# A change to a kernel

A Trainium2 kernel in raw Bass. Each change is traced through the code before it is run; then its result is given, and at the end why.

## The inputs

From the reference program:

~~~python
kernel_name = 'mk_seq_preln_d1_jaxref_r8_15c86d'
~~~

The reference program's inputs, by name, type and shape:

~~~text
L0_attn_x: float32 [32, 256, 128]
L0_attn_W_hg: float32 [384, 128]
L0_attn_b_hg: float32 [384]
L0_attn_W_out: float32 [128, 192]
L0_attn_b_out: float32 [128]
L0_attn_h0: float32 [192]
L0_ffn_ln1_g: float32 [128]
L0_ffn_ln1_b: float32 [128]
L0_ffn_ln2_g: float32 [128]
L0_ffn_ln2_b: float32 [128]
L0_ffn_Wq: float32 [128, 128]
L0_ffn_Wk: float32 [128, 128]
L0_ffn_Wv: float32 [128, 128]
L0_ffn_Wo: float32 [128, 128]
L0_ffn_Wg: float32 [128, 8]
L0_ffn_W1: float32 [8, 128, 512]
L0_ffn_b1: float32 [8, 512]
L0_ffn_W2: float32 [8, 512, 128]
L0_ffn_b2: float32 [8, 128]
~~~

## The kernel

This version passes the check below. Parts that the changes do not touch are left out, as marked.

~~~python
from contextlib import ExitStack
import numpy as np
import concourse.bass as bass
from concourse import mybir
ALU = mybir.AluOpType
ACT = mybir.ActivationFunctionType
AX = mybir.AxisListType
F32 = mybir.dt.float32
F16 = mybir.dt.float16
I32 = mybir.dt.int32
U32 = mybir.dt.uint32
P = 128
D = 128
NB, SL = 32, 256
T = NB * SL
NT = T // P
NG = NT // 4
NO = NT // 8
# ... lines 19 to 29 left out
OCT0 = [q // 4 for q in SEQ0]
# ... lines 31 to 33 left out
NBLK = BLK0[-1]
HN, HBLK = TILE0[1], BLK0[1]
# ... lines 36 to 42 left out
def constants():
# ... lines 44 to 47 left out
    blocks = np.arange(NBLK, dtype=np.float32)[None]
    edge = np.zeros((4, 4, 2, SL), np.float16)
    edge[:, :, 1, :] = MUL
    return c, edge.reshape(4, -1), blocks
def layer_kernel(nc, x, w_hg, b_hg, w_out, b_out, h0, g1, be1, g2, be2, wq, wk, wv, wo, wg, w1, b1,
# ... lines 53 to 57 left out
    hl_dram = nc.dram_tensor("qk_parts", (NB, P, 4, SL), F16, kind="Internal").ap()
    ctx = ExitStack()
    with ctx:
# ... lines 61 to 64 left out
        bank = [ctx.enter_context(nc.psum_tensor(f"bank{k}", [P, 512], F32)) for k in range(8)]
# ... lines 66 to 100 left out
        arena = sb("arena", [P, 8640])
# ... lines 102 to 113 left out
        w3h, w3l = (view(3 * D, F16).rearrange("p (a d) -> p a d", a=3) for _ in range(2))
# ... lines 115 to 122 left out
        ot = [view(NCH * 512).rearrange("p (c t) -> p c t", c=NCH) for _ in range(2)]
        zero = view(512)
        at[0] = 0
        hl = [view(2 * 4 * SL, F16).rearrange("p (b c t) -> p b c t", b=2, c=4) for _ in range(2)]
        htg = [view(2 * 512, F16).rearrange("p (c t) -> p c t", c=2) for _ in range(2)]
        at[0] = 0
        PT = [view(512) for _ in range(8)]
        CT = view(512).rearrange("p (a t) -> p a t", a=2)
        nmax = [view(2 * H).rearrange("p (t h) -> p t h", t=2) for _ in range(2)]
        nmt = [view(SL, F16)[0:H, :] for _ in range(2)]
# ... lines 133 to 138 left out
        MT_last = [view(512) for _ in range(2)]
        at[0] = 5472
        MT = view(512)
        lgs = [view(HN * NE) for _ in range(2)]
        key, oh1, oh2, l2, cum = (view(HN * NE) for _ in range(5))
        by_token = [view(HN) for _ in range(9)]
        w_2, dif = by_token[5:7]
        tot, off, nblk, endb = (view(NE) for _ in range(4))
# ... lines 147 to 154 left out
        XT = [view(2 * BS, F16).rearrange("p (c t) -> p c t", c=2) for _ in range(4)]
        G32 = [view(FC * BS) for _ in range(2)]
        GH, GL = ([QK[s][:, 2 * k:2 * k + 2, :, :].rearrange("p a b t -> p (a b t)") for s in range(4)]
                  for k in range(2))
        YB = [view(2 * D).rearrange("p (h d) -> p h d", h=2) for _ in range(2)]
        at[0] = 0
        gat = [Z, MH]
        ob = [view(4 * D).rearrange("p (n d) -> p n d", n=4) for _ in range(2)]
# ... lines 163 to 171 left out
        x_in = [sem(f"x_in{k}") for k in range(NO)]
# ... lines 173 to 214 left out
        hi_ready = sem("hi_ready")
        lo_ready = sem("lo_ready")
        v3_ready = sem("v3_ready")
        hl_out = [sem(f"hl_out{k}") for k in range(2)]
# ... lines 219 to 225 left out
        st_done = sem("st_done")
        exp_done = sem("exp_done")
# ... lines 228 to 246 left out
        cnt_read = sem("cnt_read")
# ... lines 248 to 253 left out
        lg_done = sem("lg_done")
# ... lines 255 to 259 left out
        tab_ready = sem("tab_ready")
# ... lines 261 to 283 left out
        LAST = NO - 1
# ... lines 285 to 299 left out
        def blocks(eng, first, body, second_part=None):
            for b in range(first, 4):
                body(b, b % 4)
            cut = HBLK // 4 - 2
            for r0, r1 in ((1, cut), (cut, NBLK // 4 - 2)) if second_part else ((1, NBLK // 4 - 2),):
                if second_part and r0 == cut:
                    second_part()
                with eng.Fori(r0, r1) as r:
                    for q in range(4):
                        body(4 * r + q, q)
            for b in range(NBLK - 8, NBLK):
                body(b, b % 4)
        def exists(b):
            return not isinstance(b, int) or 0 <= b < NBLK
        block = ctx.enter_context(nc.Block())
        @block.sync
        def _(sp):
            def load_x(j):
                sp.dma_start(octet(X, j), x_tok[:, 8 * j:8 * j + 8, :]).then_inc(x_in[j], 16)
            def par(dst, src):
                sp.dma_start(dst, src, allow_slow_non_contiguous=True).then_inc(params_in, 16)
            def per_channel(h, col, src):
                for c, lo, hi, u, at_ in ((0, 0, 64, 0, 0), (1, 64, 96, 0, 0), (1, 0, 32, 1, 32), (2, 32, 96, 1, 0)):
                    par(col[64 * h + at_:64 * h + at_ + hi - lo, :, c:c + 1], src[lo:hi, u::2])
            def more(dst, src):
                sp.dma_start(dst, src).then_inc(more_in, 16)
            load_x(0)
            sp.dma_start(cst[:, :], const).then_inc(const_in, 16)
            load_x(1)
            sp.dma_start(whg_in, w_hg).then_inc(hg_in, 16)
            load_x(2)
            load_x(3)
            for k, src in enumerate((wq, wk, wv)):
                sp.dma_start(w3_in[:, k, :], src).then_inc(qkv_in, 16)
            load_x(4)
            load_x(5)
            sp.wait_ge(preset, 2)
            for r in range(4):
                sp.dma_start(bo32[32 * r:32 * r + 1, :], b_out).then_inc(bout_in, 16)
            load_x(6)
            load_x(7)
            for h in range(2):
                par(wout[64 * h:64 * h + 64, :, :], w_out.rearrange("(c r) d -> r c d", r=HK))
                per_channel(h, bhg, b_hg)
                per_channel(h, h0s[:, :].rearrange("p (a c) -> p a c", a=1), h0)
            for k, src in enumerate((g1, be1, g2, be2)):
                par(aff[:, k:k + 1], src)
            par(wos[:, :], wo)
            par(wgs[:, :], wg)
            more(blkn[:, :], const_blk)
            more(b1s[:, :], b1)
            for r in (0, 32):
                more(b2in[r:r + 1, :, :], b2.rearrange("(a e) d -> a e d", a=1))
            sp.wait_ge(x_in[NO - 1], 16)
            sp.wait_ge(zero_ready, 1)
            rows = NBLK * BS // P
            xz = xs.rearrange("(p r) d -> p (r d)", r=rows)
            for k in range(rows * D // 512):
                sp.dma_start(xz[:, 1024 * k:1024 * k + 1024], zero.bitcast(F16)).then_inc(rows_clear, 16)
# ... lines 359 to 369 stand in the diff
                if n >= 4:
                    sp.wait_ge(st_done, 16 * (n - 4) + 16)
                else:
                    sp.wait_ge(edge_in, 64)
# ... lines 374 to 385 stand in the diff
                e = k % NE
                if k < NE:
                    sp.dma_start(wst[k % 2][:, :], w1[e]).then_inc(wst_in[k % 2], 16)
                else:
                    sp.dma_start(wst[k % 2][:, :].rearrange("p (c f) -> p c f", c=FC),
                                 w2[e].rearrange("(c f) d -> f c d", f=P)).then_inc(wst_in[k % 2], 16)
            load_max(0)
            for n in range(1, NB):
                if n + 2 < NB:
                    load_qk(n + 2)
                load_max(n)
                if n < 2 * NE:
                    load_weight(n - 1)
                if n == 2 * NE - 1:
                    load_weight(n)
            def store_block(b, s):
                sp.wait_ge(yb_ready, b + 1)
                sp.dma_start(ys[bass.ds(b * BS, BS), :].rearrange("(h p) d -> p h d", p=P), YB[s])\
                  .then_inc(yb_out[s], 16)
            def load_block(b, q):
                sp.dma_start_transpose(XT[q], xs[bass.ds(b * BS, BS), :]).then_inc(xt_in[q], 16)
            def blocks_io(b, q):
                if exists(b + 7):
# ... lines 409 to 415 stand in the diff
                    sp.wait_ge(up_done, b - 3)
                load_block(b, b % 4)
            blocks(sp, 0, blocks_io, second_part=lambda: sp.wait_ge(scattered[1], 32 * (NT - HN)))
            for i in range(NG):
                sp.wait_ge(comb, i + 1)
                sp.dma_start(out_tok[:, 4 * i:4 * i + 4, :], ob[i % 2]).then_inc(o_out[i % 2], 16)
            for s in range(2):
                sp.wait_ge(o_out[s], 16 * NG // 2)
        @block.gpsimd
        def _(pool):
            nc.gpsimd.memset(mhalf[:, :, :], -0.5).then_inc(preset, 1)
            def power(j, ready, done, n):
                pool.wait_ge(ready, j + 1)
                nc.gpsimd.tensor_tensor(rr[j % 2][:, 0:n, :], vv[j % 2][:, 0:n, :], mhalf[:, 0:n, :], ALU.pow)\
                    .then_inc(done, 1)
            def scaled(dst, src, j, n, t):
                return nc.gpsimd.tensor_scalar(dst, src, rr[j % 2][:, n, t:t + 1], nmr[j % 2][:, n, t:t + 1],
                                               ALU.mult, ALU.add)
            def power1(j):
                if j >= 2:
                    pool.wait_ge(xh1a, j - 1)
                    pool.wait_ge(xh1p, j - 1)
                power(j, norm1, rs1, 1)
            def normed1(j):
                pool.wait_ge(nmr1, j + 1)
                if j >= 2:
                    pool.wait_ge(tp1, j - 1)
                for t in range(4, 8):
                    last = scaled(xh[j % 2][:, t, :], X[:, 8 * j + t, :], j, 0, t)
                last.then_inc(xh1p, 1)
            nc.gpsimd.memset(bo32, 0.0).then_inc(preset, 1)
            nc.gpsimd.memset(zero, 0.0).then_inc(zero_ready, 1)
            nc.gpsimd.memset(bo16[:, :, :], 0.0).then_inc(preset, 1)
            nc.gpsimd.memset(ones16[:, :], 1.0).then_inc(preset, 1)
            for s in range(2):
                nc.gpsimd.memset(VA[s][:, :, :], 0.0).then_inc(pool_own, 1)
            nc.gpsimd.memset(ones[:, :], 1.0).then_inc(ones_ready, 1)
            for s in range(2):
                nc.gpsimd.memset(QK[s][:, :, :, :].rearrange("p g c t -> p (g c t)"), 0.0).then_inc(qk_zero, 1)
            pool.wait_ge(pool_own, 2)
            for s in range(2):
                for gg in range(2):
                    nc.gpsimd.memset(VA[s][:, :, 48 * gg + DH:48 * gg + DH + 1], 1.0).then_inc(preset, 1)
            pool.wait_ge(preset, 8)
            power1(0)
            for j in range(NO):
                if j + 1 < NO:
                    power1(j + 1)
                normed1(j)
                if j == 2:
                    pool.wait_ge(hg_in, 16)
                    nc.gpsimd.tensor_copy(whg[:, 0, :], whg_in).then_inc(whg_ready, 1)
# ... lines 468 to 495 left out
            nc.gpsimd.tensor_copy(w3h[:, :, :], w3[:, :, :]).then_inc(w3_ready, 1)
            pool.wait_ge(w3_ready, 1)
            nc.gpsimd.tensor_tensor(w3l[:, :, :], w3[:, :, :], w3h[:, :, :], ALU.subtract).then_inc(w3_ready, 1)
# ... lines 499 to 514 left out
            for j in range(NO):
                normed3(2 * j)
                normed3(2 * j + 1)
                if j + 1 < NO:
# ... lines 519 to 588 left out
                pool.wait_ge(xh5, 2 * j + 2)
                nc.gpsimd.tensor_copy(octet(MHL, j)[:, :, 0:D], xh[j % 2][:, :, :]).then_inc(hi5_ready, 1)
            def lo5(j):
                pool.wait_ge(hi5_ready, j + 1)
                nc.gpsimd.tensor_tensor(octet(MHL, j)[:, :, D:2 * D], xh[j % 2][:, :, :], octet(MHL, j)[:, :, 0:D],
                                        ALU.subtract).then_inc(mh_ready, 1)
            def base(j):
                nc.gpsimd.tensor_tensor(octet(X, j), octet(X, j), octet(Z, j), ALU.add).then_inc(base_ready, 1)
            def scatter(n, k):
                pool.indirect_dma_start(xs, bass.IndirectOffsetOnAxis(idx[:, k, n:n + 1], 0),
                                        MHL[:, n, :], None).then_inc(scattered[n // HN], 16)
            def scatter_step(i):
                return 16 * (ROUTE0 + 4) + i * 12 // 5
            sent = [0]
            def scatter_due(before):
                i = sent[0]
                if i < 2 * HN and scatter_step(i) < before:
                    if i == 0:
                        pool.wait_ge(mh_ready, OCT0[1])
                        pool.wait_ge(idx_ready, 1)
                    pool.wait_ge(st_done, min(scatter_step(i), 16 * NB - 1) + 1)
                    scatter(i // 2, i % 2)
                    sent[0] += 1
                    return True
                return False
            for b in range(2, NB + 1):
                if b < NB:
                    expand(b)
                if b - 2 < 2 * NE:
                    split_weight(b - 2)
                j, phase = divmod(b - 6, 4)
                due = 16 * b + 5
                if 0 <= j < LAST and phase == 0:
                    moments5(j)
                    scatter_due(due)
                    normed5(j, 0)
                    scatter_due(due)
                    normed5(j, 1)
                if 0 <= j < LAST and phase == 1:
                    hi5(j)
                    scatter_due(due)
                    lo5(j)
                if 0 <= j < OCT0[1] and phase == 2:
                    base(j)
                while scatter_due(due):
                    pass
            for _ in range(5):
                scatter_due(32 * NB)
            pool.wait_ge(norm_last, 1)
            nc.gpsimd.tensor_tensor(rr[1][:, 0, :], vv[1][:, 0, :], mhalf[:, 0, :], ALU.pow).then_inc(rs_last, 1)
            for _ in range(4):
                scatter_due(32 * NB)
# ... lines 641 to 648 stand in the diff
                for k in range(2):
                    ahead = 2 * (n - HN) + k - 8
# ... lines 651 to 656 stand in the diff
            for part in range(2):
                for s in range(2):
                    pool.wait_ge(yb_out[s], 8 * BLK0[part + 1])
                for n in range(TILE0[part], TILE0[part + 1]):
                    done = gat_in[1 + (n - HN) // 4 if part else 0]
                    for k in range(2):
                        if part == 0:
                            pool.wait_ge(down_done, HBLK + (2 * n + k) * (HBLK - 2) // (2 * HN) + 1)
                        pool.indirect_dma_start(gat[k][:, n, :], None, ys[0:BS * BLK0[part + 1], :],
                                                bass.IndirectOffsetOnAxis(idx[:, k, n:n + 1], 0))\
                            .then_inc(done, 16)
        @block.scalar
        def _(act):
            def copy(dst, src):
                return nc.scalar.activation(dst, src, ACT.Copy)
            def normed1(j):
                act.wait_ge(nmr1, j + 1)
                if j >= 2:
                    act.wait_ge(tp1, j - 1)
                for t in range(4):
                    last = nc.scalar.activation(xh[j % 2][:, t, :], X[:, 8 * j + t, :], ACT.Identity,
                                                bias=nmr[j % 2][:, 0, t:t + 1], scale=rr[j % 2][:, 0, t:t + 1])
                last.then_inc(xh1a, 1)
            def hi1(j):
                act.wait_ge(tp1, j + 1)
                for h in range(2):
                    last = copy(HTS[:, 0, 1024 * j + 512 * h:1024 * j + 512 * h + 512], bank[4 + 2 * (j % 2) + h][:, :])
                last.then_inc(xt_hi, 1)
            act.wait_ge(zero_ready, 1)
            for s in range(2, 4):
                qk = QK[s][:, :, :, :].rearrange("p g c t -> p (g c t)")
                for k in range(4):
                    last = copy(qk[:, 512 * k:512 * k + 512], zero)
                last.then_inc(qk_zero, 1)
            for j in range(NO):
                normed1(j)
                if j >= 1:
                    hi1(j - 1)
            hi1(NO - 1)
            act.wait_ge(b3_done, 1)
            copy(bqkv[:, :], bank[3][:, 0:3]).then_inc(b3_ready, 1)
            act.wait_ge(bias_ready, 1)
            nc.scalar.activation(h0g[:, :], h0s[:, :], ACT.Sigmoid).then_inc(h0_sig, 1)
            def gates(u):
                s, c, k = u % 3, u % NCH, u % 2
                H_, G_ = bank[2 * k][:, :], bank[2 * k + 1][:, :]
                if u >= 3:
                    act.wait_ge(scan_done, 2 * (u - 2))
                act.wait_ge(hg_done, 2 * u + 1)
                nc.scalar.activation(sh[s], H_, ACT.Sigmoid, bias=bhg[:, 0, c:c + 1]).then_inc(sig_h, 1)
                act.wait_ge(hg_done, 2 * u + 2)
                nc.scalar.activation(zg[s], G_, ACT.Sigmoid, bias=bhg[:, 1, c:c + 1])
                nc.scalar.activation(ag[s], G_, ACT.Sigmoid, bias=bh2[:, 1, c:c + 1], scale=-1.0).then_inc(sig_g, 1)
            for u in range(NCH * NO):
# ... lines 711 to 716 left out
                    last = nc.scalar.activation(Z[:, 4 * i + t, :], X[:, 4 * i + t, :], ACT.Identity,
                                                bias=nmr[j % 2][:, 0, k:k + 1], scale=rr[j % 2][:, 0, k:k + 1])
                last.then_inc(z_act, 1)
            def hi3(i):
                act.wait_ge(tp3, i + 1)
                if i >= 2:
                    act.wait_ge(qkv_done, i - 1)
                copy(htg[i % 2][:, 0, :], bank[6 + i % 2][:, :]).then_inc(ht_hi, 1)
            def parts3(i):
                s = i % 2
                act.wait_ge(qkv_done, i + 1)
                if i >= 2:
                    act.wait_ge(hl_out[s], 16 * (i // 2))
                for c in range(2):
                    last = nc.scalar.activation(hl[s][:, :, 2 * c, :],
                                                bank[3 * s + c][:, :].rearrange("p (b t) -> p b t", b=2),
                                                ACT.Identity, bias=bqkv[:, c:c + 1])
                last.then_inc(hi_ready, 1)
                copy(V32[:, 4 * i:4 * i + 4, :], bank[3 * s + 2][:, :].rearrange("p (n d) -> p n d", d=D))\
                    .then_inc(v3_ready, 1)
            for i in range(NG + 1):
                if i < NG:
                    zed(i)
                    hi3(i)
                if i >= 1:
                    parts3(i - 1)
            def exp_step(t):
                act.wait_ge(st_done, t + 1)
                if t >= 8:
                    act.wait_ge(pv_done, t // 4 - 1)
                nc.scalar.activation(PT[t % 8], bank[3 + t % 2][:, :], ACT.Exp, scale=DH ** -0.5)\
                    .then_inc(exp_done, 1)
            def max_evac(n):
                act.wait_ge(nmt_done, n + 1)
                if n >= 2:
                    act.wait_ge(nmt_in[(n - 2) % 4], 16 * ((n - 2) // 4 + 1))
                nc.scalar.activation(nmt[n % 2], bank[7][0:H, 0:SL], ACT.Copy, scale=1.0 / MUL)\
                    .then_inc(nmt_ready, 1)
            def ctx_evac(b):
                act.wait_ge(pv_done, 4 * b + 4)
                if b:
                    act.wait_ge(ctt_done, b)
                copy(CT, bank[5][:, :].rearrange("p (a t) -> p a t", a=2)).then_inc(ct_ready, 1)
            def cnt_evac(b):
                act.wait_ge(cnt_done, b + 1)
                nc.scalar.activation(CNT, bank[6][:, 0:SL], ACT.Identity, bias=bqkv[:, 2:3]).then_inc(cnt_ready, 1)
            def mt_evac(k):
                act.wait_ge(tp5, k + 1)
                if k:
                    act.wait_ge(lg_done, k)
                nc.scalar.activation(MT, bank[6][:, :], ACT.Identity, bias=aff[:, 3:4], scale=aff[:, 2:3])\
                    .then_inc(mt_ready, 1)
            def exp_gate(part):
                act.wait_ge(dif_ready, part + 1)
                n = TILE0[part + 1] - TILE0[part]
                nc.scalar.activation(w_2[:, 0:n], dif[:, 0:n], ACT.Exp).then_inc(exp6, 1)
            max_evac(0)
            for b in range(NB + 1):
                for c in range(16):
                    if b < NB:
                        exp_step(16 * b + c)
                    if c == 0 and group_at(b - 7) is not None:
                        mt_evac(group_at(b - 7))
                    if c == 2 and b == ROUTE0 + 2:
                        exp_gate(0)
                    if b > 0 and c == 3:
                        ctx_evac(b - 1)
                    if b + 1 < NB and c == 9:
                        max_evac(b + 1)
                    if b > 0 and c == 10:
                        cnt_evac(b - 1)
            act.wait_ge(nmr5, 1)
            act.wait_ge(tp5, 2 * LAST - 2)
            act.wait_ge(mh_ready, LAST - 1)
            for t in range(4):
                last = nc.scalar.activation(xh[LAST % 2][:, t, :], Z[:, 8 * LAST + t, :], ACT.Identity,
                                            bias=nmr[1][:, 0, t:t + 1], scale=rr[1][:, 0, t:t + 1])
            last.then_inc(xh5a, 1)
            for g in range(2):
                act.wait_ge(tp5, 2 * LAST + g + 1)
                nc.scalar.activation(MT_last[g], bank[g][:, :], ACT.Identity, bias=aff[:, 3:4], scale=aff[:, 2:3])\
                    .then_inc(mt_ready, 1)
            act.wait_ge(xh5a, 1)
# ... lines 800 to 806 stand in the diff
                used(act, gl_ready, b - 1)
                for c in range(FC):
                    last = nc.scalar.activation(G32[s][:, BS * c:BS * c + BS],
                                                bank[2 + 2 * s + c // 2][:, BS * (c % 2):BS * (c % 2) + BS],
                                                ACT.Gelu_apprx_tanh, bias=b1s[:, bass.ds(e * FC + c, 1)])
                last.then_inc(gelu_done, 1)
# ... lines 813 to 819 stand in the diff
            count = [0]
            def own(ins):
                ins.then_inc(dve_own, 1)
                count[0] += 1
            def settled():
                dve.wait_ge(dve_own, count[0])
            def stats(j, buf):
                for t in range(8):
                    last = V.bn_stats(mom[:, t, :], buf[:, 8 * j + t, :])
                own(last)
                settled()
            def moments(j, done, second=False):
                s = j % 2
                V.tensor_tensor(ssum[:, :], mom[:, :, 1], mom[:, :, 4], ALU.add)
                V.tensor_tensor(sdif[:, :], mom[:, :, 1], mom[:, :, 4], ALU.subtract)
                own(V.tensor_tensor(sm2[:, :], mom[:, :, 2], mom[:, :, 5], ALU.add))
                settled()
                V.tensor_scalar(mean[s][:, :], ssum[:, :], 0.5, None, ALU.mult)
                own(V.scalar_tensor_tensor(sq[:, :], sdif[:, :], D / 4.0, sdif[:, :], ALU.mult, ALU.mult))
                settled()
                own(V.tensor_tensor(sq[:, :], sm2[:, :], sq[:, :], ALU.add))
                settled()
                if second:
                    V.tensor_scalar(vv[s][:, 1, :], sq[:, :], (1.0 + EPS) / D, EPS * EPS, ALU.mult, ALU.add)
                V.tensor_scalar(vv[s][:, 0, :], sq[:, :], 1.0 / D, EPS, ALU.mult, ALU.add).then_inc(done, 1)
            def offsets(j, rs, done, n=1):
                s = j % 2
                dve.wait_ge(rs, j + 1)
                for r in range(n):
                    last = V.scalar_tensor_tensor(nmr[s][:, r, :], mean[s][:, :], -1.0, rr[s][:, r, :],
                                                  ALU.mult, ALU.mult)
                last.then_inc(done, 1)
            def moments1(j):
                dve.wait_ge(x_in[j], 16)
                stats(j, X)
                moments(j, norm1)
            def lo1(j):
                dve.wait_ge(xt_hi, j + 1)
                for h in range(2):
                    t = slice(1024 * j + 512 * h, 1024 * j + 512 * h + 512)
                    last = V.scalar_tensor_tensor(HTS[:, 1, t], HTS[:, 0, t], -1.0, bank[4 + 2 * (j % 2) + h][:, :],
                                                  ALU.mult, ALU.add)
                last.then_inc(xt_lo, 1)
            moments1(0)
            moments1(1)
            for j in range(NO):
                offsets(j, rs1, nmr1)
                if j >= 2:
                    lo1(j - 2)
                if j + 2 < NO:
                    moments1(j + 2)
                if j == NO - 2:
# ... lines 872 to 874 left out
            lo1(NO - 2)
            lo1(NO - 1)
# ... lines 877 to 906 left out
            for u in range(NCH * NO):
                product(u)
                if u + 1 < NCH * NO:
# ... lines 910 to 913 left out
            add_y(NO - 1)
            def lo3(i):
                dve.wait_ge(ht_hi, i + 1)
                V.scalar_tensor_tensor(htg[i % 2][:, 1, :], htg[i % 2][:, 0, :], -1.0, bank[6 + i % 2][:, :],
                                       ALU.mult, ALU.add).then_inc(ht_lo, 1)
            def parts3(i):
                s = i % 2
                dve.wait_ge(hi_ready, i + 1)
                for c in range(2):
                    last = V.scalar_tensor_tensor(hl[s][:, :, 2 * c + 1, :],
                                                  bank[3 * s + c][:, :].rearrange("p (b t) -> p b t", b=2),
                                                  bqkv[:, c:c + 1], hl[s][:, :, 2 * c, :], ALU.add, ALU.subtract)
                last.then_inc(lo_ready, 1)
# ... lines 927 to 931 left out
            for j in range(NO):
# ... lines 933 to 937 left out
                if j + 1 < NO:
# ... lines 939 to 944 left out
            lo3(NG - 1)
            parts3(NG - 2)
            parts3(NG - 1)
# ... lines 948 to 982 left out
            def read_logits(k):
                dve.wait_ge(lg_done, k + 1)
                part, g = divmod(k, 2 * OCT0[1])
# ... lines 986 to 994 left out
            def route(part):
# ... lines 996 to 1004 left out
                if not part:
                    dve.wait_ge(lg_read, 2 * OCT0[1])
# ... lines 1007 to 1033 left out
                V.tensor_copy(cnts, sums).then_inc(cnt_read, 1)
                dve.wait_ge(cnt_read, part + 1)
# ... lines 1036 to 1067 left out
                V.tensor_scalar(blke[:, of_blocks], blkf[:, 0:nb], float(NE - 1), None, ALU.min).then_inc(tab_ready, 1)
# ... lines 1069 to 1075 left out
                for done in (idx_ready, tab_ready, route_done):
# ... lines 1077 to 1081 left out
            for b in range(NB + 1):
                for c in range(16):
# ... lines 1084 to 1087 left out
                    if c == 5 and 2 <= b < 2 + NE:
                        if group_at(b - 7) is not None:
                            dve.wait_ge(lg_done, group_at(b - 7) + 1)
# ... lines 1091 to 1099 left out
            for _ in first_route:
# ... lines 1101 to 1115 left out
            dve.wait_ge(lg_done, 2 * NO)
            step(V.tensor_copy(lgs[1][:, NE * (HN - 8):NE * HN], bank[2][:, 0:8 * NE]))
            dve.wait_ge(lg_read, 2 * LAST)
            for _ in route(1):
# ... lines 1120 to 1130 left out
            def experts(b, q):
# ... lines 1132 to 1135 left out
            blocks(dve, -2, experts)
            y_out(NBLK - 1, 1)
            dve.wait_ge(base_ready, NO)
            for i in range(NG):
                if i < GRP0[1]:
                    dve.wait_ge(gat_in[0], 32 * HN)
# ... lines 1142 to 1158 left out
        def _(pe):
            def mm(dst, lhsT, rhs, start=True, stop=True):
                return nc.tensor.matmul(dst, lhsT, rhs, start=start, stop=stop)
# ... lines 1162 to 1166 left out
            for j in range(NO):
# ... lines 1168 to 1175 left out
            for c in range(3):
                last = mm(bank[3][:, c:c + 1], w3[:, c, :], aff[:, 1:2])
# ... lines 1178 to 1181 left out
            def hidden_gate(u):
# ... lines 1183 to 1190 left out
                for k in range(2):
                    w = slice(DI * k + HK * c, DI * k + HK * c + HK)
                    for n, (wp, xp) in enumerate(((0, 0), (0, 1), (1, 0))):
                        for h in range(2):
                            last = mm(bank[2 * s + k][HK * h:HK * h + HK, :], whg[:, wp, w],
# ... lines 1196 to 1198 left out
            def y_step(j):
# ... lines 1200 to 1202 left out
                for t in range(4):
                    d = slice(P * t, P * t + P)
                    for c in range(-1, NCH):
                        for h in range(2):
                            r = slice(HK * h, HK * h + HK)
                            dst = bank[4 + 2 * (j % 2) + h][:, d]
                            if c < 0:
                                last = mm(dst, ones16[r, :], bo16[r, 0, :], stop=False)
                            else:
                                last = mm(dst, ot[j % 2][r, c, d], wout[r, c, :], start=False, stop=c == NCH - 1)
                last.then_inc(y_done, 1)
            for u in range(NCH * NO):
# ... lines 1215 to 1217 left out
            y_step(NO - 1)
# ... lines 1219 to 1223 left out
            def qkv(i):
                s = i % 2
                pe.wait_ge(ht_lo, i + 1)
                if i >= 2:
                    pe.wait_ge(lo_ready, i - 1)
                    pe.wait_ge(v3_ready, i - 1)
                pairs = ((w3h, 0), (w3h, 1), (w3l, 0))
                for c in range(2):
                    for n, (w, xp) in enumerate(pairs):
                        mm(bank[3 * s + c][:, :], w[:, c, :], htg[s][:, xp, :], start=n == 0, stop=n == 2)
                for t in range(4):
                    for n, (w, xp) in enumerate(pairs):
                        last = mm(bank[3 * s + 2][:, P * t:P * t + P], htg[s][:, xp, P * t:P * t + P], w[:, 2, :],
# ... lines 1237 to 1239 left out
            pe.wait_ge(x1_ready, NG)
            for i in range(NG + 1):
                if i < NG:
# ... lines 1243 to 1245 left out
            def st_half(t, kt):
                n, g, j = t // 16, t // 4 % 4, t % 4
                k = QK[n % 4][32 * j:32 * j + 32, g, :, :]
                return mm(bank[3 + t % 2][:, SL * kt:SL * kt + SL], k[:, 1, P * kt:P * kt + P], k[:, 0, :])
            def s_half(u, qt):
                n, g, j = u // 16, u // 4 % 4, u % 4
                k = QK[n % 4][32 * j:32 * j + 31, g, :, :]
                return mm(bank[u % 3][:, SL * qt:SL * qt + SL], k[:, 0, P * qt:P * qt + P], k[:, 1, :])
# ... lines 1254 to 1279 left out
            def pv(G):
# ... lines 1281 to 1287 left out
                for kt in range(2):
                    for j in range(4):
                        c = 64 * (8 * kt + 4 * gp + j) + 32 * gg
                        last = mm(bank[5][32 * j:32 * j + 32, SL * gp:SL * gp + SL],
# ... lines 1292 to 1295 left out
            def max_t(n):
                pe.wait_ge(max_done, 16 * n + 16)
                if n > 0:
                    pe.wait_ge(nmt_ready, n)
                    pe.wait_ge(x3_ready, max(n - 2, 0))
                for qt in range(2):
                    last = mm(bank[7][0:H, P * qt:P * qt + P], nmax[n % 2][:, qt, :], ident)
                last.then_inc(nmt_done, 1)
            def b1_shift(k, half):
                if half == 0:
                    pe.wait_ge(wst_in[k % 2], 16 * (k // 2 + 1))
                    pe.wait_ge(x3_ready, k + 1)
                for c in range(FC // 2 * half, FC // 2 * half + FC // 2):
                    last = mm(bank[7][:, 256 + FC * k + c:256 + FC * k + c + 1], wst[k % 2][:, P * c:P * c + P],
                              aff[:, 3:4])
                if half == 1:
                    last.then_inc(b1_done, 1)
            def ctx_t(b):
                pe.wait_ge(ct_ready, b + 1)
                if b:
                    pe.wait_ge(cnt_ready, b)
                for qt in range(2):
                    for gp in range(2):
                        last = nc.tensor.transpose(bank[6][:, SL * qt + P * gp:SL * qt + P * gp + P],
                                                   CT[:, gp, P * qt:P * qt + P], ident)
                last.then_inc(ctt_done, 1)
            def ctx_n(b):
                pe.wait_ge(cn_ready, b + 1)
                for qt in range(2):
                    last = nc.tensor.transpose(bank[6][:, P * qt:P * qt + P], CN[:, qt, :], ident)
                last.then_inc(cnt_done, 1)
            def ctx_o(b, more):
                pe.wait_ge(cnt_ready, b + 1)
                if more:
                    pe.wait_ge(nmt_ready, b + 3)
                for qt in range(2):
                    last = mm(bank[7][:, P * qt:P * qt + P], CNT[:, P * qt:P * qt + P], wos[:, :])
                last.then_inc(wo_done, 1)
            def tp5_group(k):
                j, g = divmod(k, 2)
                pe.wait_ge(xh5, k + 1)
                transposes(bank[6], xh[j % 2], 4 * g).then_inc(tp5, 1)
            def logits(k, dst, mt, tiles=range(4)):
                if tiles[0] == 0:
                    pe.wait_ge(mt_ready, k + 1)
                for t in tiles:
                    last = mm(dst[:, NE * t:NE * t + NE], mt[:, P * t:P * t + P], wgs[:, :])
                if tiles[-1] == 3:
                    last.then_inc(lg_done, 1)
            def counts(part, dst):
                pe.wait_ge(tot_ready, part + 1)
                mm(dst[:, 0:NE], ones[:, 0:P], tot)
# ... lines 1348 to 1355 stand in the diff
            pe.wait_ge(v3_ready, NG)
            for t in range(16 * NB + 16):
                b, c = t // 16, t % 16
                if b < NB:
                    scores(t, t + LEAD, True, t + LEAD < 16 * NB)
                if c % 4 == 2 and 6 <= t < 16 * NB + 6:
                    pv((t - 6) // 4)
                if c < 2 and 2 <= b < 2 + NE:
                    b1_shift(b - 2, c)
                if c in (3, 4) and group_at(b - 7) is not None:
                    pe.wait_ge(x3_ready, b - 1)
                    pe.wait_ge(lg_read, group_at(b - 7))
                    logits(group_at(b - 7), bank[7][:, 288:288 + 4 * NE], MT, range(2 * c - 6, 2 * c - 4))
                if c == 3 and b == ROUTE0 + 2:
                    pe.wait_ge(x3_ready, b - 1)
                    counts(0, bank[7][:, 320:320 + 2 * NE])
                if b > 0 and c == 5:
                    if group_at(b - 7) is not None:
                        pe.wait_ge(mt_ready, group_at(b - 7) + 1)
                    ctx_t(b - 1)
                if b + 1 < NB and c == 8:
                    if 2 <= b < 2 + NE:
                        pe.wait_ge(b1_added, b - 1)
                    if group_at(b - 7) is not None:
                        pe.wait_ge(lg_read, group_at(b - 7) + 1)
                    if b == ROUTE0 + 2:
                        pe.wait_ge(cnt_read, 1)
                    max_t(b + 1)
                if b > 0 and c == 9:
                    ctx_n(b - 1)
                if b > 0 and c == 12:
                    ctx_o(b - 1, b + 1 < NB)
                if c == 13 and group_at(b - 6) is not None:
                    tp5_group(group_at(b - 6))
            pe.wait_ge(x3_ready, NB)
            pe.wait_ge(xh5a, 1)
            transposes(bank[0], xh[LAST % 2], 0).then_inc(tp5, 1)
            pe.wait_ge(xh5d, 1)
            transposes(bank[1], xh[LAST % 2], 4).then_inc(tp5, 1)
# ... lines 1395 to 1401 stand in the diff
                return pe.value_load(blke[0:1, bass.ds(b, 1)], min_val=0, max_val=NE - 1)
            def up_part(w, e, c):
                return w[:, bass.ds(e, 1), P * c:P * c + P].rearrange("p a f -> p (a f)")
            def up(b, q, e):
                for c in range(FC):
                    dst = bank[2 + 2 * (q % 2) + c // 2][:, BS * (c % 2):BS * (c % 2) + BS]
                    mm(dst, up_part(w1h, e, c), XT[q][:, 0, :], stop=False)
                    yield
                    mm(dst, up_part(w1h, e, c), XT[q][:, 1, :], start=False, stop=False)
                    yield
                    last = mm(dst, up_part(w1l, e, c), XT[q][:, 0, :], start=False)
                    if c < FC - 1:
                        yield
                last.then_inc(up_done, 1)
                yield
            def down(b, q, e):
                for h in range(2):
                    dst = bank[6 + q % 2][:, 2 * P * h:2 * P * h + 2 * P]
                    for c in range(FC):
                        x = slice(BS * c + P * h, BS * c + P * h + P)
                        w = w2p[:, bass.ds(e, 1), c, :, :].rearrange("p a k d -> p (a k d)")
                        mm(dst, GH[q][:, x], w, start=c == 0, stop=False)
                        yield
                        w = w2p[:, bass.ds(e, 1), c, 0, :].rearrange("p a d -> p (a d)")
                        mm(dst[:, 0:P], GL[q][:, x], w, start=False, stop=False)
                        yield
                    last = mm(dst[:, P:2 * P], ones16[:, :], b2h[:, bass.ds(e, 1), :].rearrange("p a d -> p (a d)"),
                              start=False)
                    if h == 0:
                        yield
                last.then_inc(down_done, 1)
                yield
            known = {}
            carried = [pe.alloc_register(f"expert{k}") for k in range(4)]
            def experts(b, q):
                looped = not isinstance(b, int)
                u, qu = b + 3, (q + 3) % 4
                base = q if looped else b
                if looped and q == 0:
                    known.clear()
                    known.update((k, pe.snap(carried[k], min_val=0, max_val=NE - 1)) for k in range(4))
                if not looped and b == NBLK - 8:
                    known.clear()
                for x, k in ((u, base + 3), (b, base)):
                    if exists(x) and k not in known:
                        known[k] = expert_of(x)
                ups, downs = [], []
                if exists(u):
                    pe.wait_ge(xt_in[qu], 4 * (u - qu) + 16)
                    used(pe, gelu_done, u - 1)
                    ups = up(u, qu, known[base + 3])
                if exists(b):
                    pe.wait_ge(gl_ready, b + 1)
                    used(pe, yb_ready, b - 1)
                    downs = down(b, q, known[base])
                for turn in range(12):
                    for _ in zip(range(1), ups):
                        pass
                    for _ in zip(range(1 + turn % 2), downs):
                        pass
                    if turn == 4 and exists(b + 4):
                        known[base + 4] = expert_of(b + 4)
# ... lines 1464 to 1470 stand in the diff
    a = {k: np.asarray(v) for k, v in inputs.items()}
    const, const_sel, const_blk = constants()
    arrays = {
        "x": a["L0_attn_x"],
        "w_hg": a["L0_attn_W_hg"].T,
        "b_hg": a["L0_attn_b_hg"].reshape(4, HC).T,
        "w_out": a["L0_attn_W_out"].T,
        "b_out": a["L0_attn_b_out"].reshape(1, D),
        "h0": a["L0_attn_h0"].reshape(2, HC).T,
        "g1": a["L0_ffn_ln1_g"].reshape(D, 1),
        "be1": a["L0_ffn_ln1_b"].reshape(D, 1),
        "g2": a["L0_ffn_ln2_g"].reshape(D, 1),
        "be2": a["L0_ffn_ln2_b"].reshape(D, 1),
        "wq": a["L0_ffn_Wq"],
        "wk": a["L0_ffn_Wk"],
        "wv": a["L0_ffn_Wv"],
        "wo": a["L0_ffn_Wo"],
        "wg": a["L0_ffn_Wg"],
        "w1": a["L0_ffn_W1"],
        "b1": a["L0_ffn_b1"].reshape(NE, FC, P).transpose(2, 0, 1).reshape(P, NE * FC),
        "w2": a["L0_ffn_W2"],
        "b2": a["L0_ffn_b2"],
        "const": const,
        "const_sel": const_sel,
        "const_blk": const_blk,
    }
    arrays = {k: np.ascontiguousarray(v) for k, v in arrays.items()}
    nc = bacc.Bacc("TRN2", target_bir_lowering=False, num_devices=1)
    args = [nc.dram_tensor(k, v.shape, mybir.dt.from_np(v.dtype), kind="ExternalInput").ap()
            for k, v in arrays.items()]
    args.append(nc.dram_tensor("out", (NB, SL, D), F32, kind="ExternalOutput").ap())
    layer_kernel(nc, *args)
    return run_bass_kernel_spmd(nc, [arrays], core_ids=[0]).results[0]["out"]
~~~

## The check

Each version is built for the chip and then run in the instruction-level simulator with its race detector on. The run must end, and the outputs must be finite and agree with the reference within bounds. A version can fail by a data race, a semaphore race, a deadlock, NaN or inf, wrong values, a read of memory that it has not written, or a refusal by the build. The simulator fills memory that was never written with NaN and refuses most reads of bytes that still belong to an earlier tile. The race detector takes semaphore waits and drains, with what follows from them, as order. Queue order serves between TensorE's matmuls and transposes, except in the row-tile case below; on another engine it does not order a compute instruction's write after an earlier compute instruction's read, whatever the distance. It also counts as data races, when nothing orders them, two engines on one PSUM bank and 32-partition quadrant, reads included; two matmuls from different row tiles of one tiling mode into one bank and quadrant; and two Pool instructions in which different Q7 cores both read or both write the same 16 partitions, the cores being counted from each operand's start partition. A wait on an engine's compute instruction covers its earlier compute instructions. Most reads of SBUF or PSUM bytes last written under another tensor's name are refused, padding included.

## Change 1, to the kernel above

~~~diff
--- before.py
+++ after.py
@@ -359,11 +359,6 @@
             sp.wait_ge(qk_zero, 4)
             for s in range(4):
                 sp.dma_start(QK[s][31::32, :, :, :].rearrange("j g c t -> j (g c t)"), const_sel).then_inc(edge_in, 16)
-            for i in range(NG):
-                sp.wait_ge(hi_ready, i + 1)
-                sp.wait_ge(lo_ready, i + 1)
-                sp.dma_start(hl_dram[2 * i:2 * i + 2].rearrange("b p c t -> p b (c t)"),
-                             hl[i % 2].rearrange("p b c t -> p b (c t)")).then_inc(hl_out[i % 2], 16)
             def load_qk(n):
                 k = n // 2
                 sp.wait_ge(hl_out[k % 2], 16 * (k // 2 + 1))
@@ -374,12 +369,17 @@
                 for r, (q, k) in enumerate(((0, 2), (1, 2), (0, 3))):
                     sp.dma_start(QK[n % 4][r::4, :, :, :], hl_dram[n, :, q:k + 1:k - q, :]
                                  .rearrange("(m g) c t -> m g c t", g=4)).then_inc(qk_in[n % 4], 16)
+            for i in range(NG):
+                sp.wait_ge(hi_ready, i + 1)
+                sp.wait_ge(lo_ready, i + 1)
+                sp.dma_start(hl_dram[2 * i:2 * i + 2].rearrange("b p c t -> p b (c t)"),
+                             hl[i % 2].rearrange("p b c t -> p b (c t)")).then_inc(hl_out[i % 2], 16)
+                if 3 <= i < 6:
+                    load_qk(i - 3)
             def load_max(n):
                 sp.wait_ge(nmt_ready, n + 1)
                 sp.dma_start(QK[n % 4][31::32, :, 0, :], nmt[n % 2])\
                   .then_inc(nmt_in[n % 4], 16)
-            for n in range(3):
-                load_qk(n)
             def load_weight(k):
                 if k >= 2:
                     sp.wait_ge(wsplit, 2 * (k - 1))
@@ -409,7 +409,7 @@
                     sp.wait_ge(up_done, b + 4)
                     load_block(b + 7, (q + 3) % 4)
                 store_block(b, q % 2)
-            sp.wait_ge(tab_ready, 2)
+            sp.wait_ge(lg_done, 2 * NO)
             sp.wait_ge(scattered[0], 32 * HN)
             for b in range(7):
                 if b >= 4:
@@ -641,8 +641,6 @@
             lo5(LAST)
             while scatter_due(32 * NB):
                 pass
-            for j in range(OCT0[1], NO):
-                base(j)
             pool.wait_ge(mh_ready, NO)
             pool.wait_ge(idx_ready, 2)
             for n in range(HN, NT):
@@ -651,6 +649,8 @@
                     if ahead >= 0:
                         pool.wait_ge(down_done, ahead * (HBLK - 10) // (2 * (NT - HN) - 8) + 1)
                     scatter(n, k)
+                if (n - HN) % 4 == 3 and 8 <= n - HN < 24:
+                    base(OCT0[1] + (n - HN - 8) // 4)
             pool.wait_ge(base_ready, NO)
             pool.wait_ge(scattered[0], 32 * HN)
             pool.wait_ge(scattered[1], 32 * (NT - HN))
@@ -800,7 +800,7 @@
             act.wait_ge(xh5d, 1)
             copy(octet(MHL, LAST)[:, :, 0:D], xh[LAST % 2][:, :, :]).then_inc(hi5_ready, 1)
             exp_gate(1)
-            act.wait_ge(tab_ready, 2)
+            act.wait_ge(tab_ready, 1)
             def gelu(b, s):
                 e = act.value_load(blke[0:1, bass.ds(b, 1)], min_val=0, max_val=NE - 1)
                 act.wait_ge(up_done, b + 1)
@@ -813,7 +813,7 @@
             def experts(b, q):
                 if exists(b + 2):
                     gelu(b + 2, q % 2)
-            blocks(act, -2, experts)
+            blocks(act, -2, experts, second_part=lambda: act.wait_ge(tab_ready, 2))
         @block.vector
         def _(dve):
             V = nc.vector
@@ -1348,8 +1348,14 @@
                 mm(dst[:, NE:2 * NE], cst[:, C_TRI:C_TRI + P], tot).then_inc(cnt_sum, 1)
             pe.wait_ge(lo_ready, NG - 1)
             pe.wait_ge(v3_ready, NG - 1)
+            def warm(n):
+                for _ in range(n):
+                    mm(bank[6][:, :], w3h[:, 0, :], htg[0][:, 0, :])
+            warm(24)
             for u in range(LEAD):
                 scores(0, u, False, True)
+                if u % 4 == 3:
+                    warm(4)
                 if u == 17:
                     max_t(0)
             pe.wait_ge(lo_ready, NG)
@@ -1395,7 +1401,8 @@
             for g in range(2):
                 logits(2 * LAST + g, bank[2][:, 4 * NE * g:4 * NE * g + 4 * NE], MT_last[g])
             counts(1, bank[4][:, 0:2 * NE])
-            pe.wait_ge(tab_ready, 2)
+            pe.wait_ge(tab_ready, 1)
+            pe.wait_ge(cnt_read, 2)
             pe.wait_ge(wsplit, 4 * NE)
             pe.wait_ge(b2_ready, 1)
             def expert_of(b):
@@ -1464,7 +1471,7 @@
                     if turn == 8 and (looped and q == 3 or not looped and b == 3):
                         for k in range(4):
                             pe.reg_mov(carried[k], known[4 + k])
-            blocks(pe, -3, experts)
+            blocks(pe, -3, experts, second_part=lambda: pe.wait_ge(tab_ready, 2))
 def kernel(**inputs):
     import concourse.bacc as bacc
     from concourse.bass_utils import run_bass_kernel_spmd
~~~

### Trace

**1. Hunks in order.**
- sync: the hl store loop (`hl_dram`, `hl_out`) moves below `load_qk`, and `load_qk(0..2)` is issued at i = 3, 4, 5. The old loop `for n in range(3)` goes.
- sync: `tab_ready >= 2` becomes `lg_done >= 2 * NO` before the first XT loads.
- pool: `base(OCT0[1]..NO-1)` moves between the part 1 scatters.
- scalar: `tab_ready >= 1` at entry, and 2 at `second_part`.
- tensor: `warm` matmuls into `bank[6]` from `w3h` and `htg[0]`, 24 first and then 4 after every fourth score.
- tensor: `tab_ready >= 1` plus `cnt_read >= 2` at entry, and `tab_ready >= 2` at `second_part`.

**2. Constants.** T = 8192, NT = 64, NG = 16, NO = 8, LAST = 7. `lgs[1][:, NE * (HN - 8):NE * HN]` takes the last octet of part 1, so NT - HN = HN = 32, and part 1 begins at octet 4.

**3. Interleaved loads, semaphore values.** At i = 3, `load_qk(0)` has k = 0 and waits for `hl_out[0] >= 16`. Stores 0 and 2 have both been issued on that semaphore. Can increments of store 2 meet the wait while store 0 is still landing? Store 2 needs `hi_ready >= 3`, and ACT's `parts3(2)` waits for `hl_out[0] >= 16` first, when only store 0 had been issued. So store 0 had landed completely. `load_qk(1)` at i = 4 uses the same bytes' semaphore, with store 4 gated by 32. `load_qk(2)` at i = 5 has k = 1 and waits for `hl_out[1] >= 16`; store 3 was issued only after 16 there, store 5 only after 32. The Trainium skill's DMA page warns about two in-flight DMAs on one semaphore; these are chained, so the hazard is absent.

**4. Interleaved loads, destination and progress.** `qk_zero >= 4` and the `edge_in >= 64` branch (n < 4) precede the writes of QK slots 0, 1, 2. Rows `r::4` with r = 0, 1, 2 never meet rows 31, 63, 95, 127. The waits need only stores already issued, so stores 6 to 15 go on. `load_qk(3)` still comes at n = 1 in the later loop. No cycle forms.

**5. Warm matmuls, operands.** `w3h[:, 0, :]` is [128,128] fp16, `htg[0][:, 0, :]` is [128,512] fp16, and the output is one bank of 512 fp32: legal. `htg[0][:, 0, :]` was last written by `hi3(14)`; `qkv(14)` waited for `ht_lo >= 15`, which follows `ht_hi`. It is initialised and ordered.

**6. Warm matmuls, aliasing of htg.** From at = 0, two `hl` take 1024 words each, so `htg[0]` is at words 2048 to 2559, exactly `PT[4]`. Can `exp_step(4)` overwrite it during a warm matmul? ACT's exp steps wait for `st_done`, and the initial loop calls `scores(0, u, False, True)`, with the st half off. The first st comes in the main loop, after every warm in TensorE order, and the wait covers earlier matmuls. Closed.

**7. Warm matmuls, aliasing of w3h.** `PT` and `CT` end at word 4608; `nmax` and `nmt` follow there, and DVE writes `nmax` while the later warms read `w3h`. Does `w3h` lie in those words? It must lie outside 0 to 3071, since it serves with `hl` and `htg`. The views between it and its base are in omitted lines, so this place stays open; no printed line shows an overlap.

**8. Warm matmuls, bank 6.** The last phase-3 readers are `hi3(14)` and `lo3(14)`, covered by `ht_lo >= 15`; group 15 uses bank 7. The 32-row scores go to banks 0 to 2, so no other row tile shares bank 6. The next user is `ctx_t(0)`, on the same engine, and each of its readers waits for its own semaphore. PSUM is free of conflict.

**9. TensorE entry to the experts.** Without `tab_ready >= 2`, `up(0)` writes banks 2 and 3 and `up(1)` banks 4 and 5 while DVE may be in `route(1)`. DVE reads logits from bank 2 before `tot_ready`, and counts from bank 4 with `V.tensor_copy(cnts, sums).then_inc(cnt_read, 1)`. The new `cnt_read >= 2` follows both. Does the route read the bank again afterwards? In part 0 the same function releases bank 7 to `max_t` on `cnt_read >= 1`, so the same release point serves. Banks 0 and 1 are not used by the experts, and 6 and 7 are behind `x3_ready >= NB` and its predecessors.

**10. Table entries.** Let cut = HBLK // 4 - 2. The first Fori ends with b = 4*cut - 1, at most HBLK - 9. TensorE asks for b + 4, at most HBLK - 5; ACT for b + 2, at most HBLK - 7. All are part 0 entries, published by the first `tab_ready`. Both second loops begin after `tab_ready >= 2`, and the tail blocks follow. DVE's part 1 writes go to `of_blocks`; its definition is omitted, but the part split agrees with these bounds.

**11. ACT entry.** `exp_gate(1)` waits for `dif_ready >= 2` just before, so the earlier DVE work on `b1s` is covered. G32 is written only after `up_done`, itself after `cnt_read >= 2`. Does G32, XT or YB touch the live route scratch? Route views start at 5984, after MT at 5472. XT (1024), G32 (2048) and YB (512) need 3584 words, which cannot follow the scratch inside 8640, so the cursor was reset. Its value is omitted; at 0 they end at 3584, clear of the scratch.

**12. sync's new wait.** `lg_done` gets 2 per octet, 16 in all, so `>= 16` is reachable and is the last one. It follows TensorE's reads of PT, CT, MT_last, and `x3_ready >= NB` for DVE. Then `scattered[0] >= 1024` orders xs. Blocks 0 to 3 load at once, 4 to 6 wait for `up_done`, and TensorE is free to raise it. Later loads reach at most b + 7 = HBLK - 1 before `second_part`.

**13. Moved bases.** (n - HN) % 4 == 3 within 8 to 23 gives 11, 15, 19, 23, hence j = 4, 5, 6, 7: exactly four calls. They stand after `lo5(LAST)` and before `base_ready >= NO`, so gathers into Z and DVE's final use still follow. The scatters' `down_done` waits need no base, because DVE asks for `base_ready` only after its blocks. No deadlock.

**14. Expert progress.** DVE finishes `route(1)` from `counts(1)` and `exp_gate(1)`, both issued before the relaxed waits. TensorE's wait for `gl_ready` then resolves, and `tab_ready` 2 arrives without needing any expert block.

**15. Weighing.** No certain fault appears. The riskiest new access is the repeated warm read in the reused arena: `htg[0]` is closed by ACT's `st_done` wait, while `w3h` against `nmax` rests on omitted placement. Early bank reuse is closed by `cnt_read >= 2`. The forecast is a pass, with a data race as the residual risk.

Verdict before the run: it passes the check (chance of passing: 80 in 100).

### Result

The version failed with a data race.

~~~text
RaceCondition: Single-core race (core 0)
WRITE(arena) without proper synchronization with prior op READ(arena) that updates hl_out0 to 128, but this WRITE only waited on hl_out0 >= 112. The prior op is SDMA packets on HWDGE queue of SP (qSPDynamicHW) engines 0,1,2,3,4,5,6,7,8,9,10,11,12,13,14,15 (#112 on engine 0).
Prior Instruction I-204 :  SP DMACopy wait:S[lo_ready]>=15 out=[dt.float16@qk_parts_set+3670016:[[1024, 128], [131072, 2], [1, 1024]]] in=[dt.float16@arena_set:[[17280, 128], [1024, 2], [1, 1024]]] queue=qSPDynamicHW mode=Copy oob_is_err=True cce_op=AluOpType.bypass single_packet=False ant_dge_precooked=True  update:S[hl_out0]+=16
Current Instruction I-2815 : ACT Activation wait:S[st_done]>=1 out=[dt.float32@arena_set:[[8640, 128], [1, 512]]] in=[dt.float32@bank3_set:[[512, 128], [1, 512]], 0, 0.3535533905932738, 0] func=ActivationFunctionType.Exp  update:S[exp_done]++1
~~~

## Trying a fix

The prior op is the SP store of group 14, the eighth on `hl_out[0]` (to 128), reading `hl[0]`. The current write is `exp_step(0)` into `PT[0]`, at the same arena offset 0; ACT's last wait on that semaphore, in `parts3(14)`, is 112. Before the change, `load_qk(0)` followed every store on SP's queue. Within each ring its writes came after the stores' reads, and `qk_in` carried that through the scores to `st_done`. Issuing `load_qk(i - 3)` inside the store loop puts the first loads ahead of stores 6 to 15, so `st_done` no longer covers the read of store 14. Store 15 has the same slip: `hl[1]` spans `PT[2]` and `PT[3]`. A repair must have both semaphores reach 128 before the first exp. ACT writes `PT`, so waiting there leaves the early loads in place.

~~~diff
--- before.py
+++ after.py
@@ -771,4 +771,6 @@
                 n = TILE0[part + 1] - TILE0[part]
                 nc.scalar.activation(w_2[:, 0:n], dif[:, 0:n], ACT.Exp).then_inc(exp6, 1)
+            for s in range(2):
+                act.wait_ge(hl_out[s], 16 * NG // 2)
             max_evac(0)
             for b in range(NB + 1):
~~~

Each `hl_out` semaphore receives eight increments of 16, so 128 means every store has finished reading `hl`. The two waits follow ACT's `parts3(15)`, and the stores need nothing that ACT issues later, so no deadlock arises. The new risk is small. The remaining risk lies in parts after the first exp that the failure hid: early XT loads beside `route(1)`, whose offsets are omitted, and the earlier expert entry. A pass is likely. Chance of passing: 82 in 100.

The patched version passed the check.

The pass confirms that the two waits cure this fault; the patched version was not run on a chip. All three early loads stay, but ACT's `max_evac(0)` and first exps now wait for the last stores. "before the first exp" is too strict for `hl_out[1]`: `hl[1]` meets `PT[2]`, so `exp_step(2)` is the first that needs it. Nor must every repair wait for these counts: the kernel before the change passed without either wait for 128 on ACT, since its first loads stood behind all the stores. That `qk_in` carries the order to `st_done` guesses at left-out lines. No hunk was tested alone.

## Why change 1 failed

The Trainium skill's DMA page gives the rule: on one queue of one engine, a later descriptor's completion shows that earlier ones have finished reading; nothing is ordered across engines. `load_qk(0)` has 32 rows (`r::4`), hence 16 engines, so it used to protect the stores' sources. `load_max(0)` still follows, but its four partitions reach at most four engines. A chip lacks the order too: a late read would store exp values into `qk_parts`.

The trace in hindsight. Step 4 holds in what it says, but it stopped short. It examined where the moved loads write and which waits they need, but not what their old place after the stores had proved to later engines. Step 6 computed the aliasing for `htg[0]` and `PT[4]` only, against TensorE's warm reads. The same sum puts `PT[0]` and `PT[1]` on `hl[0]`, and `PT[2]` and `PT[3]` on `hl[1]`, which SP's stores read.

Step 15 therefore named the wrong residual access, `w3h` against `nmax`; the message does not report that pair, and the patched version passed without a change to it.

Step 12 has a slip: the first loop ends at b = HBLK - 9 at most, as step 10 says, so b + 7 is at most HBLK - 2, not HBLK - 1. The bound still holds.

To carry over. When a DMA is moved ahead of others on its queue, list the earlier DMAs whose reads it used to prove finished, and check every later overwrite of their source buffers. A later DMA on fewer engines is no substitute for the full count of their own semaphore.
